# A change to a kernel

A Trainium2 kernel in raw Bass. Each change is traced through the code before it is run; then its result is given, and at the end why.

## The inputs

From the reference program:

~~~python
kernel_name = 'mk_conv_preact_d2_conv_nhwc768_r4_aff2fd'
~~~

The reference program's inputs, by name, type and shape:

~~~text
x: float32 [1, 16, 16, 192]
L0_conv_wq: float32 [192, 192]
L0_conv_bq: float32 [192]
L0_conv_wk: float32 [192, 192]
L0_conv_bk: float32 [192]
L0_conv_wv: float32 [192, 192]
L0_conv_bv: float32 [192]
L0_conv_wo: float32 [192, 192]
L0_conv_bo: float32 [192]
L0_conv_rel_pos_h: float32 [31, 16]
L0_conv_rel_pos_w: float32 [31, 16]
L1_conv_W_qkv: float32 [576, 192]
L1_conv_b_qkv: float32 [576]
L1_conv_A_q: float32 [4, 192]
L1_conv_B_q: float32 [192, 4]
L1_conv_A_v: float32 [4, 192]
L1_conv_B_v: float32 [192, 4]
L1_conv_rel_h: float32 [31, 16]
L1_conv_rel_w: float32 [31, 16]
L1_conv_W_proj: float32 [192, 192]
L1_conv_b_proj: float32 [192]
~~~

## The kernel

This version passes the check below. Parts that the changes do not touch are left out, as marked.

~~~python
from contextlib import ExitStack
import concourse.bass as bass
from concourse import mybir
F32 = mybir.dt.float32
F32R = mybir.dt.float32r
ALU = mybir.AluOpType
ACT = mybir.ActivationFunctionType
AX = mybir.AxisListType
LAYERS = 2
P = 128
HW = 16
T = HW * HW
TT = T // P
C = 192
CH = 96
NC = C // CH
NH = 12
D = C // NH
G4 = 4
NG = NH // G4
PAIRS = NH // 2
GROUP = C // 32
R = 2 * HW - 1
RANK = 4
EPS = 1e-5
# ... lines 26 to 33 stand in the diff
            return ctx.enter_context(nc.sbuf_tensor(name, shape, dt))
        def sem(name):
            return ctx.enter_context(nc.semaphore(name))
# ... lines 37 to 43 stand in the diff
        onehot = sb("onehot", [P, HW, HW])
        head_mask = sb("head_mask", [P, G4])
        pick_q = sb("pick_q", [P, G4, P], F32R)
        pick_k = sb("pick_k", [P, G4, 64], F32R)
        pick_rh = sb("pick_rh", [P, G4, P], F32R)
# ... lines 49 to 68 stand in the diff
        warm = sb("warm", [1, 1])
        gmean = sb("gmean", [CH, LAYERS, NC])
        ev = sb("ev", [CH, LAYERS, NC])
        vare = sb("vare", [CH, LAYERS, NC])
        rstd = sb("rstd", [CH, LAYERS, NC])
        xn = sb("xn", [CH + 1, NC, T])
        zq = sb("zq", [P, NG, T], F32R)
        zk = sb("zk", [P, NG, T], F32R)
        va = sb("va", [P, TT, NH, VW])
        rr_hi = sb("rr_hi", [P, NG, T], F32R)
        rr_lo = sb("rr_lo", [P, NG, T], F32R)
        qs = sb("qs", [P, NH, T], F32R)
        ks = sb("ks", [P, NH, T], F32R)
        nm = sb("nm", [P, PAIRS, 2, TT])
        nmhl = sb("nmhl", [P, PAIRS, TT, 2, 2], F32R)
        nmt = sb("nmt", [4, PAIRS, T], F32R)
        pt = sb("pt", [P, PAIRS, 2, TT, T])
        ot = sb("ot", [P, NG, T])
        rinv = sb("rinv", [P, NG, TT, G4])
        on = sb("on", [P, TT, C])
# ... lines 89 to 119 stand in the diff
        K_BANK = [0, 1, 2, 3, 0, 1]
        Q_BANK = [2, 3, 7, 4, 5, 6]
        S_BANK = [0, 1]
        ST_BANK = [2, 4]
# ... lines 124 to 164 stand in the diff
            sp.wait_ge(stored, 16)
        def rel_src(which, half):
            v = ps[0:64, REL_BANK + 2 * which + half, 0:8 * NG * HW]
            if which == 0:
                return v.rearrange("p (h g w) -> p g h w", g=NG, w=HW)
            return v.rearrange("p (w g h) -> p g h w", g=NG, h=HW)
        def rel_dst(tile, which, half):
            v = tile[64 * which:64 * which + 64, :, :].rearrange("p g (h w) -> p g h w", w=HW)
            return v[:, :, 8 * half:8 * half + 8, :] if which == 0 else v[:, :, :, 8 * half:8 * half + 8]
        def chunk_rows(which, g):
            m = 64 * (g + NG * which)
            return ps[m % P:m % P + 64, m // P, 0:T]
        @block.gpsimd
        def _(pool):
            def inverse_deviation(l):
                pool.wait_ge(var_sb, l + 1)
                pool.tensor_tensor(rstd[:, l, :], vare[:, l, :], pow_exp[:, :],
                                   ALU.pow).then_inc(rstd_sb, 1)
            pool.memset(ident[:, :], 0.0).then_inc(zeroed, 1)
            pool.wait_ge(zeroed, 1)
# ... lines 185 to 218 stand in the diff
            inverse_deviation(1)
        @block.scalar
# ... lines 221 to 236 stand in the diff
            copy(ident_r[:, :], ident[:, :]).then_inc(made_ident_r, 1)
# ... lines 238 to 254 stand in the diff
                act.wait_ge(ksel_ps, PAIRS * l + p + 1)
                copy(ks[0:64, 2 * p:2 * p + 2, :].rearrange("p a t -> p (a t)"),
                     ps[0:64, K_BANK[p], :]).then_inc(ks_act, 1)
            def query_tiles(l, p):
                act.wait_ge(qsel_ps, PAIRS * l + p + 1)
                copy(qs[:, 2 * p:2 * p + 2, :].rearrange("p a t -> p (a t)"),
                     ps[:, Q_BANK[p], :]).then_inc(qs_act, 1)
            def max_rows(l, p):
                act.wait_ge(nmt_ps, PAIRS * l + p + 1)
                copy(nmt[:, p, :], ps[0:4, NM_BANK, 0:T]).then_inc(nmt_sb, 1)
            def probabilities(l, p):
                act.wait_ge(st_ps, PAIRS * l + p + 1)
                act.activation(pt[:, p, :, :, :].rearrange("p a k t -> p a (k t)"),
                               ps[:, ST_BANK[p % 2]:ST_BANK[p % 2] + 2, :], ACT.Exp,
# ... lines 269 to 281 stand in the diff
                        copy((zq, zk)[which][0:64, g, :], chunk_rows(which, g)).then_inc(z_hi, 1)
                    if l == 0:
                        key_onehots(2 * which)
                        key_onehots(2 * which + 1)
                for which in range(2):
                    for half in range(2):
                        act.wait_ge(rel_ps, 4 * l + 2 * which + half + 1)
                        copy(rel_dst(rr_hi, which, half), rel_src(which, half)).then_inc(rr_hi_sb, 1)
                    if which == 0:
                        key_tiles(l, 0)
                        key_tiles(l, 2)
# ... lines 293 to 299 left out
                    if p == 0:
                        max_rows(l, 1)
                    probabilities(l, p)
                    if p + 2 < PAIRS:
                        max_rows(l, p + 2)
                for kc in range(2):
                    act.wait_ge(ont_ps, 2 * l + kc + 1)
                    copy(ont[0:ON_ROWS[kc], kc, :],
                         ps[0:ON_ROWS[kc], ONT_BANK[kc], 0:T]).then_inc(ont_sb, 1)
            act.wait_ge(y_ps, NC + 1)
            copy(res[:, 0, :], ps[:, Y_BANK, 0:C]).then_inc(res_act, 1)
# ... lines 311 to 318 stand in the diff
            dve.memset(pick_rl[:, :, 0:96].bitcast(F32), 0.0).then_inc(pick_zero, 1)
            dve.wait_ge(made_ident, 1)
            dve.tensor_reduce(head_mask[:, :], ident[:, :].rearrange("p (s j c) -> p j s c", s=2, j=G4),
                              AX.XY, ALU.add).then_inc(made_mask, 1)
            dve.wait_ge(made_gavg, 1)
            dve.tensor_tensor(gdev[:, :], ident[0:CH, 0:CH], gavg[:, :], ALU.subtract).then_inc(made_gdev, 1)
            def key_tiles(l, p):
                dve.wait_ge(ksel_ps, PAIRS * l + p + 1)
                dve.tensor_copy(ks[0:64, 2 * p:2 * p + 2, :].rearrange("p a t -> p (a t)"),
                                ps[0:64, K_BANK[p], :]).then_inc(ks_dve, 1)
            def normalise(l, g):
                dve.wait_ge(oq_ps, NG * l + g + 1)
                q = ps[:, O_BANK[g], T:2 * T].rearrange("p (t j d) -> p t j d", t=TT, j=G4)
                dve.reciprocal(rinv[:, g, :, :], q[:, :, :, D]).then_inc(ri_sb, 1)
                dve.wait_ge(ri_sb, NG * l + g + 1)
                dve.tensor_tensor(
                    on[:, :, 64 * g:64 * g + 64].rearrange("p t (j d) -> p t j d", d=D), q[:, :, :, 0:D],
                    rinv[:, g, :, :].unsqueeze(3).to_broadcast([P, TT, G4, D]), ALU.mult).then_inc(on_sb, 1)
            def query_tiles(l, p):
                dve.wait_ge(qsel_ps, PAIRS * l + p + 1)
                dve.tensor_copy(qs[:, 2 * p:2 * p + 2, :].rearrange("p a t -> p (a t)"),
                                ps[:, Q_BANK[p], :]).then_inc(qs_dve, 1)
            def maxima(l, p):
                for a in range(2):
                    dve.wait_ge(s_ps, NH * l + 2 * p + a + 1)
                    dve.tensor_reduce(nm[:, p, a, :], ps[:, S_BANK[a], :].rearrange("p (t k) -> p t k", k=T),
                                      AX.X, ALU.max, negate=True).then_inc(max_sb, 1)
                by_tile = nm[:, p, :, :].rearrange("p a t -> p t a")
                dve.wait_ge(max_sb, NH * l + 2 * p + 2)
                dve.tensor_copy(nmhl[:, p, :, :, 0], by_tile).then_inc(nm_hi, 1)
                dve.wait_ge(nm_hi, PAIRS * l + p + 1)
                dve.tensor_tensor(nmhl[:, p, :, :, 1], by_tile, nmhl[:, p, :, :, 0].bitcast(F32),
                                  ALU.subtract).then_inc(nm_lo, 1)
            def out_columns(l, n):
                g, r0, r1 = ((0, 0, P), (1, 0, P), (2, 0, 64), (2, 64, P))[n]
                dve.wait_ge(o_ps, 4 * l + n + 1)
# ... lines 355 to 362 stand in the diff
                dve.wait_ge(bn, 4 * l + 4)
                dve.wait_ge(gn_ps, 2 * l + 1)
                for ic in range(NC):
                    dev = ps[0:CH, GN_BANK[l], 2 + ic:3 + ic]
                    dve.scalar_tensor_tensor(out=ev[:, l, ic:ic + 1], in0=dev, scalar=dev,
                                             in1=mv[:, l, ic, 1:2],
                                             op0=ALU.mult, op1=ALU.add).then_inc(ev_sb, 1)
                dve.tensor_copy(gmean[:, l, :], ps[0:CH, GN_BANK[l], 0:2]).then_inc(mean_sb, 1)
                dve.wait_ge(gn_ps, 2 * l + 2)
# ... lines 372 to 378 stand in the diff
                                      rstd[:, l, ic:ic + 1], ALU.subtract, ALU.mult).then_inc(xn_sb, 1)
# ... lines 380 to 386 stand in the diff
                    for k in range(LAYERS):
                        dve.wait_ge(rello_sb, k + 1)
                        for part, half in enumerate((rel_hi, rel_lo)):
                            dve.tensor_tensor(
                                table[k][:, part, :, :, :].rearrange("p s r j -> p (s r) j"),
                                half[:, k, :].bitcast(F32).unsqueeze(2).to_broadcast([P, 2 * R, G4]),
                                head_mask[:, :].unsqueeze(1).to_broadcast([P, 2 * R, G4]),
                                ALU.mult).then_inc(tab_sb, 1)
                for which in range(2):
                    for g in range(NG):
                        z = (zq, zk)[which]
                        dve.wait_ge(z_hi, 6 * l + NG * which + g + 1)
                        dve.tensor_tensor(z[64:P, g, :], chunk_rows(which, g), z[0:64, g, :].bitcast(F32),
                                          ALU.subtract).then_inc(z_lo, 1)
                dve.wait_ge(v_ps, l + 1)
                dve.tensor_copy(va[:, :, :, 0:D], ps[:, V_BANK, 0:TT * C].rearrange(
                    "p (t h d) -> p t h d", t=TT, d=D)).then_inc(v_sb, 1)
                for which in range(2):
                    for half in range(2):
                        n = 4 * l + 2 * which + half + 1
                        dve.wait_ge(rr_hi_sb, n)
                        dve.tensor_tensor(rel_dst(rr_lo, which, half), rel_src(which, half),
                                          rel_dst(rr_hi, which, half).bitcast(F32),
                                          ALU.subtract).then_inc(rr_lo_sb, 1)
                    if which == 0:
                        key_tiles(l, 1)
                    else:
                        key_tiles(l, 3)
                        key_tiles(l, 5)
                query_tiles(l, 1)
# ... lines 417 to 437 stand in the diff
            dve.tensor_copy(res[:, 1, :], ps[:, Y_BANK + 1, 0:C]).then_inc(res_dve, 1)
        @block.tensor
        def _(pe):
            mm = pe.matmul
            def keep_busy(l, n):
# ... lines 443 to 464 stand in the diff
                pe.wait_ge(made_gdev, 1)
                mm(ps[0:CH, GN_BANK[l], 0:2], gavg[:, :], mv[:, l, :, 0], start=True, stop=True)
                mm(ps[0:CH, GN_BANK[l], 2:4], gdev[:, :], mv[:, l, :, 0], start=True,
                   stop=True).then_inc(gn_ps, 1)
            def group_variance(l):
# ... lines 470 to 478 stand in the diff
                else:
                    pe.wait_ge(ks_dve, len(K_DVE) * l + K_DVE.index(p) + 1)
            def queries_out(l, p):
                if p in Q_ACT:
                    pe.wait_ge(qs_act, len(Q_ACT) * l + Q_ACT.index(p) + 1)
                else:
                    pe.wait_ge(qs_dve, len(Q_DVE) * l + Q_DVE.index(p) + 1)
            def query_rows(l, p):
                if Q_BANK[p] < 4:
                    keys_out(l, K_BANK.index(Q_BANK[p]))
                else:
                    pe.wait_ge(rr_lo_sb, 4 * l + 4)
                for a in range(2):
                    h = 2 * p + a
                    mm(ps[:, Q_BANK[p], a * T:(a + 1) * T], pick_q[:, h % G4, :], zq[:, h // G4, :],
                       start=(a == 0), stop=False, skip_group_check=True)
            def relative_rows(l, p):
                for part, (pick, rr, split) in enumerate(((pick_rh, rr_hi, rr_hi_sb), (pick_rl, rr_lo, rr_lo_sb))):
                    pe.wait_ge(split, 4 * l + 4)
                    for a in range(2):
                        h = 2 * p + a
                        last = mm(ps[:, Q_BANK[p], a * T:(a + 1) * T], pick[:, h % G4, :], rr[:, h // G4, :],
                                  start=False, stop=(part == 1), skip_group_check=True)
                last.then_inc(qsel_ps, 1)
# ... lines 503 to 505 left out
            def scores(l, p):
# ... lines 507 to 511 left out
                for a in range(2):
                    if p >= 1:
                        pe.wait_ge(max_sb, NH * l + 2 * p + a - 1)
                    for t in range(TT):
                        last = mm(ps[:, S_BANK[a], t * T:(t + 1) * T],
                                  qs[:, 2 * p + a, t * P:(t + 1) * P], ks[:, 2 * p + a, :],
                                  start=True, stop=True)
                    last.then_inc(s_ps, 1)
            def scores_t(l, p):
# ... lines 521 to 526 left out
                for a in range(2):
                    for t in range(TT):
                        mm(ps[:, ST_BANK[p % 2] + a, t * T:(t + 1) * T],
                           ks[:, 2 * p + a, t * P:(t + 1) * P], qs[:, 2 * p + a, :],
                           start=(t == 0), stop=False, skip_group_check=True)
            def turn_max(l, p):
# ... lines 533 to 537 left out
                pe.wait_ge(nm_lo, PAIRS * l + p + 1)
                for t in range(TT):
                    last = mm(ps[0:4, NM_BANK, t * P:(t + 1) * P],
                              nmhl[:, p, t, :, :].rearrange("p a s -> p (a s)"), ident_r[:, :],
                              start=True, stop=True)
                last.then_inc(nmt_ps, 1)
            def add_max(l, p):
                if l == 0 and p == 0:
                    pe.wait_ge(made_ones4, 1)
                pe.wait_ge(nmt_sb, PAIRS * l + p + 1)
                for a in range(2):
                    for t in range(TT):
                        last = mm(ps[:, ST_BANK[p % 2] + a, t * T:(t + 1) * T], ones4[:, a, :], nmt[:, p, :],
                                  start=False, stop=True, skip_group_check=True)
                last.then_inc(st_ps, 1)
            def probs_v(l, n):
                g, heads = ((0, (0, 1, 2, 3)), (1, (0, 1, 2, 3)), (2, (0, 1)), (2, (2, 3)))[n]
                if n == 0:
                    queries_out(l, Q_BANK.index(O_BANK[0]))
                    pe.wait_ge(v_sb, l + 1)
                    pe.wait_ge(made_va, 1)
                elif n == 1:
                    pe.wait_ge(on_sb, NG * l + 1)
                elif n == 2:
                    pe.wait_ge(max_sb, NH * l + NH)
                pe.wait_ge(p_sb, PAIRS * l + (2, 4, 5, 6)[n])
                for t in range(TT):
                    for j in heads:
                        last = mm(ps[32 * j:32 * j + 32, O_BANK[g], 0:T], va[:, t, G4 * g + j, :],
                                  pt[:, 2 * g + j // 2, j % 2, t, :], start=(t == 0), stop=(t == TT - 1))
                last.then_inc(o_ps, 1)
            def turn_out(l, g):
                pe.wait_ge(ot_sb, 4 * l + (1, 2, 4)[g])
                for t in range(TT):
                    last = pe.transpose(ps[:, O_BANK[g], T + t * P:T + (t + 1) * P],
                                        ot[:, g, t * P:(t + 1) * P], ident[:, :])
                last.then_inc(oq_ps, 1)
            def turn_on(l, kc):
                pe.wait_ge(on_sb, NG * l + 2 + kc)
                for t in range(TT):
                    last = pe.transpose(ps[0:ON_ROWS[kc], ONT_BANK[kc], t * P:(t + 1) * P],
                                        on[:, t, kc * P:kc * P + ON_ROWS[kc]], ident[:, :])
# ... lines 580 to 595 stand in the diff
                if l == 0:
                    return mm(ps[0:CH, Y_BANK + m, 0:T], wout[0][0:k, kc, m * CH:(m + 1) * CH],
                              ont[0:k, kc, :], start=False, stop=(kc == 1), skip_group_check=True)
# ... lines 599 to 681 stand in the diff
                        if which == 0:
                            moving = zq[:, :, i * HW:(i + 1) * HW]
                        else:
                            moving = zq[:, :, :].rearrange("p g (h w) -> p g h w", w=HW)[:, :, :, i]
                        b, c = REL_BANK + 2 * which + i // 8, (i % 8) * NG * HW
                        for part in range(2):
                            last = mm(ps[0:64, b, c:c + NG * HW],
                                      table[l][:, part, which, HW - 1 - i:2 * HW - 1 - i, :].rearrange(
                                          "p r j -> p (r j)"), moving, start=(part == 0), stop=(part == 1))
                        if i % 8 == 7:
                            last.then_inc(rel_ps, 1)
                    for p in ((0, 1, 2), (3, 4, 5))[which]:
                        if p == 0:
                            pe.wait_ge(made_pick, 2)
# ... lines 696 to 699 left out
                        for a in range(2):
                            h = 2 * p + a
                            last = mm(ps[0:64, K_BANK[p], a * T:(a + 1) * T], pick_k[:, h % G4, :],
                                      zk[:, h // G4, :], start=True, stop=True)
                        last.then_inc(ksel_ps, 1)
                pe.wait_ge(pick_zero, 4)
                pe.wait_ge(made_pick, 6)
# ... lines 707 to 721 left out
                for p in range(PAIRS):
                    if p + 1 < PAIRS:
                        scores_t(l, p + 1)
                    if p + 3 < PAIRS:
                        scores(l, p + 3)
                    if p + 2 < PAIRS:
                        turn_max(l, p + 2)
                    if p + 1 < PAIRS:
                        add_max(l, p + 1)
                    if p in (2, 4):
                        probs_v(l, p // 2 - 1)
                    if p == 5:
# ... lines 734 to 773 stand in the diff
    attention_layers(nc, *args)
    r = _run(nc, [arrays], core_ids=[0])
    return r.results[0]["out_0_dram"]
~~~

## The check

Each version is built for the chip and then run in the instruction-level simulator with its race detector on. The run must end, and the outputs must be finite and agree with the reference within bounds. A version can fail by a data race, a semaphore race, a deadlock, NaN or inf, wrong values, a read of memory that it has not written, or a refusal by the build. The simulator fills memory that was never written with NaN and refuses most reads of bytes that still belong to an earlier tile. The race detector takes semaphore waits and drains, with what follows from them, as order. Queue order serves between TensorE's matmuls and transposes, except in the row-tile case below; on another engine it does not order a compute instruction's write after an earlier compute instruction's read, whatever the distance. It also counts as data races, when nothing orders them, two engines on one PSUM bank and 32-partition quadrant, reads included; two matmuls from different row tiles of one tiling mode into one bank and quadrant; and two Pool instructions in which different Q7 cores both read or both write the same 16 partitions, the cores being counted from each operand's start partition. A wait on an engine's compute instruction covers its earlier compute instructions. Most reads of SBUF or PSUM bytes last written under another tensor's name are refused, padding included.

## Change 1, to the kernel above

~~~diff
--- before.py
+++ after.py
@@ -26,8 +26,7 @@
 SCALE = [float(D) ** 0.5, float(D) ** -0.5]
 LORA_SCALE = 1.0 / RANK
 VW = 32
-def attention_layers(nc, x, wq, bq, wk, bk, wv, bv, wo, bo, rel_h0, rel_w0,
-                     w_qkv, b_qkv, a_q, b_q, a_v, b_v, rel_h1, rel_w1, w_proj, b_proj, out):
+def attention_layers(nc, x, w_in0, w_out0, w_in1, w_out1, lora, rel, out):
     ctx = ExitStack()
     with ctx:
         def sb(name, shape, dt=F32):
@@ -37,7 +36,6 @@
         ident = sb("ident", [P, P])
         ident_r = sb("ident_r", [P, P], F32R)
         busy = sb("busy", [P, T], mybir.dt.bfloat16)
-        anti = sb("anti", [R, R])
         gavg = sb("gavg", [CH, CH])
         gdev = sb("gdev", [CH, CH])
         pow_exp = sb("pow_exp", [CH, NC])
@@ -49,20 +47,13 @@
         pick_rl = sb("pick_rl", [P, G4, P], F32R)
         ones4_raw = sb("ones4_raw", [4, 2, P])
         ones4 = sb("ones4", [4, 2, P], F32R)
-        wqk = [sb(f"wqk{l}", [CH + 1, NC, 2 * C]) for l in range(LAYERS)]
-        wvv = [sb(f"wvv{l}", [CH + 1, NC, C]) for l in range(LAYERS)]
+        win = [sb(f"win{l}", [CH + 1, NC, 3 * C]) for l in range(LAYERS)]
         wout = [sb(f"wout{l}", [P, 2, C]) for l in range(LAYERS)]
-        wraw = sb("wraw", [CH, 6, C])
-        wpraw = sb("wpraw", [CH, NC, C])
-        lora_a = sb("lora_a", [RANK, 2, C])
-        lora_b = sb("lora_b", [CH, 2, NC, RANK])
-        lora_bt = sb("lora_bt", [RANK, 2, C])
-        rel_raw = sb("rel_raw", [R, 4, D])
-        rel_rep = sb("rel_rep", [R, 4, 8, D])
+        lora_ab = sb("lora_ab", [RANK, 4, C])
+        rel_raw = sb("rel_raw", [P, LAYERS, 2 * R])
         rel_hi = sb("rel_hi", [P, LAYERS, 2 * R], F32R)
         rel_lo = sb("rel_lo", [P, LAYERS, 2 * R], F32R)
         table = [sb(f"table{l}", [P, 2, 2, R, G4], F32R) for l in range(LAYERS)]
-        xin = sb("xin", [P, TT, C])
         xt = [sb(f"xt{l}", [CH, NC, T]) for l in range(LAYERS)]
         stats = sb("stats", [CH, LAYERS, NC, 6])
         mv = sb("mv", [CH, LAYERS, NC, 2])
@@ -89,31 +80,28 @@
         ont = sb("ont", [P, 2, T])
         res = sb("res", [P, TT, C])
         ps = ctx.enter_context(nc.psum_tensor("ps", [P, 8, 512], F32))
-        ld_x, ld_wqk, ld_wv, ld_rel, ld_wo, ld_qkv = (sem(n) for n in (
-            "ld_x", "ld_wqk", "ld_wv", "ld_rel", "ld_wo", "ld_qkv"))
-        ld_b1, ld_lora, ld_proj, ld_bproj, stored = (sem(n) for n in (
-            "ld_b1", "ld_lora", "ld_proj", "ld_bproj", "stored"))
-        zeroed, made_ident, made_anti, made_gavg, made_ones4, made_xones, made_va = (sem(n) for n in (
-            "zeroed", "made_ident", "made_anti", "made_gavg", "made_ones4", "made_xones", "made_va"))
-        made_gdev, made_mask, made_pick, made_rep = (sem(n) for n in (
-            "made_gdev", "made_mask", "made_pick", "made_rep"))
+        ld_x, ld_rel, ld_win, ld_wout, ld_lora, stored = (sem(n) for n in (
+            "ld_x", "ld_rel", "ld_win", "ld_wout", "ld_lora", "stored"))
+        zeroed, made_ident, made_gavg, made_ones4, made_ones, made_va = (sem(n) for n in (
+            "zeroed", "made_ident", "made_gavg", "made_ones4", "made_ones", "made_va"))
+        made_gdev, made_mask, made_pick = (sem(n) for n in ("made_gdev", "made_mask", "made_pick"))
         pick_zero, made_keys, made_ident_r, made_busy = (sem(n) for n in (
             "pick_zero", "made_keys", "made_ident_r", "made_busy"))
-        (xt_ps, tab_ps, gn_ps, qk_ps, v_ps, rel_ps, ksel_ps, qsel_ps, s_ps, st_ps, nmt_ps, o_ps,
-         oq_ps, ont_ps, y_ps, bt_ps, wt_ps, wpt_ps) = (sem(n) for n in (
-            "xt_ps", "tab_ps", "gn_ps", "qk_ps", "v_ps", "rel_ps", "ksel_ps", "qsel_ps", "s_ps",
-            "st_ps", "nmt_ps", "o_ps", "oq_ps", "ont_ps", "y_ps", "bt_ps", "wt_ps", "wpt_ps"))
+        (gn_ps, qk_ps, v_ps, rel_ps, ksel_ps, qsel_ps, s_ps, st_ps, nmt_ps, o_ps, oq_ps, ont_ps,
+         y_ps, lora_ps) = (sem(n) for n in (
+            "gn_ps", "qk_ps", "v_ps", "rel_ps", "ksel_ps", "qsel_ps", "s_ps", "st_ps", "nmt_ps",
+            "o_ps", "oq_ps", "ont_ps", "y_ps", "lora_ps"))
         (warmed, xt_sb, relhi_sb, z_hi, rr_hi_sb, ks_act, qs_act, nmt_sb, p_sb, ont_sb,
-         wv_sb, wpt_sb, res_act) = (sem(n) for n in (
+         res_act) = (sem(n) for n in (
             "warmed", "xt_sb", "relhi_sb", "z_hi", "rr_hi_sb", "ks_act", "qs_act", "nmt_sb", "p_sb",
-            "ont_sb", "wv_sb", "wpt_sb", "res_act"))
+            "ont_sb", "res_act"))
         (rello_sb, tab_sb, bn, var_sb, ev_sb, mean_sb, xn_sb, z_lo, v_sb, rr_lo_sb, ks_dve, qs_dve,
-         max_sb, nm_hi, nm_lo, ot_sb, ri_sb, on_sb, bt_sb, wt_sb, res_dve) = (sem(n) for n in (
+         max_sb, nm_hi, nm_lo, ot_sb, ri_sb, on_sb, wl_sb, res_dve) = (sem(n) for n in (
             "rello_sb", "tab_sb", "bn", "var_sb", "ev_sb", "mean_sb", "xn_sb", "z_lo", "v_sb",
             "rr_lo_sb", "ks_dve", "qs_dve", "max_sb", "nm_hi", "nm_lo", "ot_sb", "ri_sb", "on_sb",
-            "bt_sb", "wt_sb", "res_dve"))
+            "wl_sb", "res_dve"))
         rstd_sb = sem("rstd_sb")
-        X_BANK = [[0, 1], [2, 3]]
+        X_BANK = [2, 3]
         GN_BANK, VAR_BANK = [4, 5], [5, 0]
         V_BANK = 3
         REL_BANK = 4
@@ -124,41 +112,25 @@
         O_BANK, NM_BANK = [6, 6, 1], 7
         ONT_BANK = [7, 4]
         Y_BANK = 2
-        BT_BANK, WQK_BANK, WV_BANK, WP_BANK = 0, 0, 6, 7
-        BUSY_BEFORE_QK = [4, 34]
+        LORA_BANK = 6
+        BUSY_AT_START, BUSY_BEFORE_MEANS, BUSY_BEFORE_VARIANCE, BUSY_BEFORE_QK = 21, [8, 16], 10, 28
         BUSY_BANK = [7, 4]
         K_ACT, K_DVE = (0, 2, 4), (1, 3, 5)
         Q_ACT, Q_DVE = (0, 2, 3, 4, 5), (1,)
         ON_ROWS = [P, C - P]
-        tokens = x.rearrange("b h w c -> (b h w) c").rearrange("(t p) c -> p t c", p=P)
         out_tokens = out.rearrange("b h w c -> (b h w) c").rearrange("(t p) c -> p t c", p=P)
-        def row(v):
-            return v.rearrange("(a n) -> a n", a=1)
-        def chunks(w):
-            return w.rearrange("(k p) n -> p k n", p=CH)
         block = ctx.enter_context(nc.Block())
         @block.sync
         def _(sp):
-            sp.dma_start(xin[:, :, :], tokens).then_inc(ld_x, 16)
-            for n, rel in enumerate((rel_h0, rel_w0, rel_h1, rel_w1)):
-                sp.dma_start(rel_raw[:, n, :], rel).then_inc(ld_rel, 16)
-            sp.dma_start(wqk[0][0:CH, :, 0:C], chunks(wq)).then_inc(ld_wqk, 16)
-            sp.dma_start(wqk[0][0:CH, :, C:2 * C], chunks(wk)).then_inc(ld_wqk, 16)
-            sp.dma_start(wqk[0][CH:CH + 1, 0, 0:C], row(bq)).then_inc(ld_wqk, 16)
-            sp.dma_start(wqk[0][CH:CH + 1, 0, C:2 * C], row(bk)).then_inc(ld_wqk, 16)
-            sp.dma_start(wvv[0][0:CH, :, :], chunks(wv)).then_inc(ld_wv, 16)
-            sp.dma_start(wvv[0][CH:CH + 1, 0, :], row(bv)).then_inc(ld_wv, 16)
-            sp.dma_start(wraw[:, :, :], chunks(w_qkv)).then_inc(ld_qkv, 16)
-            for s, (a, b) in enumerate(((a_q, b_q), (a_v, b_v))):
-                sp.dma_start(lora_a[:, s, :], a).then_inc(ld_lora, 16)
-                sp.dma_start(lora_b[:, s, :, :], chunks(b)).then_inc(ld_lora, 16)
-            sp.dma_start(wout[0][:, 0, :], wo[0:P, :]).then_inc(ld_wo, 16)
-            sp.dma_start(wout[0][0:C - P, 1, :], wo[P:C, :]).then_inc(ld_wo, 16)
-            sp.dma_start(wout[0][C - P:C - P + 1, 1, :], row(bo)).then_inc(ld_wo, 16)
-            sp.dma_start(wpraw[:, :, :], chunks(w_proj)).then_inc(ld_proj, 16)
-            sp.dma_start(wqk[1][CH:CH + 1, 0, :], row(b_qkv)[:, 0:2 * C]).then_inc(ld_b1, 16)
-            sp.dma_start(wvv[1][CH:CH + 1, 0, :], row(b_qkv)[:, 2 * C:3 * C]).then_inc(ld_b1, 16)
-            sp.dma_start(wout[1][C - P:C - P + 1, 1, :], row(b_proj)).then_inc(ld_bproj, 16)
+            sp.dma_start(xt[0][:, :, :], x.rearrange("(k p) t -> p k t", p=CH)).then_inc(ld_x, 16)
+            sp.dma_start(rel_raw[:, :, :], rel).then_inc(ld_rel, 16)
+            for l, (w_in, w_out) in enumerate(((w_in0, w_out0), (w_in1, w_out1))):
+                sp.dma_start(win[l][:, 0, :], w_in[0:CH + 1, :]).then_inc(ld_win, 16)
+                sp.dma_start(win[l][0:CH, 1, :], w_in[CH + 1:C + 1, :]).then_inc(ld_win, 16)
+                if l == 0:
+                    sp.dma_start(lora_ab[:, :, :], lora).then_inc(ld_lora, 16)
+                sp.dma_start(wout[l][:, 0, :], w_out[0:P, :]).then_inc(ld_wout, 16)
+                sp.dma_start(wout[l][0:C - P + 1, 1, :], w_out[P:C + 1, :]).then_inc(ld_wout, 16)
             sp.wait_ge(res_act, 1)
             sp.wait_ge(res_dve, 1)
             sp.dma_start(out_tokens, res[:, :, :]).then_inc(stored, 16)
@@ -185,34 +157,31 @@
             pool.affine_select(out=ident[:, :], in_=ident[:, :], compare_op=ALU.not_equal, fill=1.0,
                                base=0, pattern=[[-1, P]], channel_multiplier=1).then_inc(made_ident, 1)
             pool.memset(gavg[:, :], 1.0 / GROUP).then_inc(zeroed, 1)
-            pool.memset(anti[:, :], 0.0).then_inc(zeroed, 1)
-            pool.wait_ge(zeroed, 3)
-            pool.affine_select(out=anti[:, :], in_=anti[:, :], compare_op=ALU.not_equal, fill=1.0,
-                               base=-(R - 1), pattern=[[1, R]], channel_multiplier=1).then_inc(made_anti, 1)
+            pool.wait_ge(zeroed, 2)
             gv = gavg[:, :].rearrange("p (g k) -> p g k", k=GROUP)
             pool.affine_select(out=gv, in_=gv, compare_op=ALU.is_ge, fill=0.0, base=0,
                                pattern=[[-GROUP, CH // GROUP], [0, GROUP]],
                                channel_multiplier=1).then_inc(zeroed, 1)
-            pool.wait_ge(zeroed, 4)
+            pool.wait_ge(zeroed, 3)
             pool.affine_select(out=gv, in_=gv, compare_op=ALU.is_ge, fill=0.0, base=GROUP - 1,
                                pattern=[[GROUP, CH // GROUP], [0, GROUP]],
                                channel_multiplier=-1).then_inc(made_gavg, 1)
             pool.memset(pow_exp[:, :], -0.5).then_inc(zeroed, 1)
             pool.memset(onehot[:, :, :], 0.0).then_inc(zeroed, 1)
             for n, steps in enumerate(([-1, 0], [0, -1], [-1, 0], [0, -1])):
-                pool.wait_ge(zeroed, 6 + n)
+                pool.wait_ge(zeroed, 5 + n)
                 pool.affine_select(out=onehot[:, :, :], in_=onehot[:, :, :], compare_op=ALU.not_equal,
                                    fill=1.0, base=-(64 + D * n), pattern=[[s_, HW] for s_ in steps],
                                    channel_multiplier=1).then_inc(zeroed, 1)
             inverse_deviation(0)
             pool.memset(va[:, :, :, D:VW], 0.0).then_inc(zeroed, 1)
             pool.memset(ones4_raw[:, :, :], 1.0).then_inc(zeroed, 1)
-            pool.wait_ge(zeroed, 12)
+            pool.wait_ge(zeroed, 11)
             pool.memset(va[:, :, :, D:D + 1], 1.0).then_inc(made_va, 1)
             pool.affine_select(out=ones4_raw[:, :, :], in_=ones4_raw[:, :, :],
                                compare_op=ALU.is_ge, fill=0.0, base=0, pattern=[[-2, 2], [0, P]],
                                channel_multiplier=1).then_inc(zeroed, 1)
-            pool.wait_ge(zeroed, 13)
+            pool.wait_ge(zeroed, 12)
             pool.affine_select(out=ones4[:, :, :], in_=ones4_raw[:, :, :],
                                compare_op=ALU.is_ge, fill=0.0, base=1, pattern=[[2, 2], [0, P]],
                                channel_multiplier=-1).then_inc(made_ones4, 1)
@@ -221,16 +190,11 @@
         def _(act):
             def copy(dst, src, scale=1.0):
                 return act.activation(dst, src, ACT.Copy, scale=scale)
-            def layer_input(l):
+            def layer_input():
                 for ic in range(NC):
-                    act.wait_ge(bn, 4 * l + ic + 1)
-                    copy(xt[l][:, ic, :], ps[0:CH, X_BANK[l][ic], 0:T]).then_inc(xt_sb, 1)
+                    act.wait_ge(bn, 4 + ic + 1)
+                    copy(xt[1][:, ic, :], ps[0:CH, X_BANK[ic], 0:T]).then_inc(xt_sb, 1)
             act.activation(warm[:, :], nc.const_aps.scalar_like(0.0, warm[:, :]), ACT.Exp).then_inc(warmed, 1)
-            layer_input(0)
-            act.wait_ge(ld_rel, 64)
-            for n in range(4):
-                copy(rel_rep[:, n, :, :],
-                     rel_raw[:, n, :].unsqueeze(1).to_broadcast([R, 8, D])).then_inc(made_rep, 1)
             act.wait_ge(made_ident, 1)
             by_head = ident[:, :].rearrange("p (s j c) -> p j s c", s=2, j=G4)
             by_pos = ident[:, :].rearrange("p (k j) -> p j k", j=G4)
@@ -238,17 +202,16 @@
             for n in range(2):
                 copy(pick_k[:, :, :].rearrange("p j (s r c) -> p r j s c", s=2, r=2)[:, n],
                      by_head).then_inc(made_pick, 1)
-            act.wait_ge(tab_ps, 1)
+            act.wait_ge(ld_rel, 16)
             for l in range(LAYERS):
-                copy(rel_hi[:, l, :], ps[:, 3, l * 2 * R:(l + 1) * 2 * R],
-                     scale=1.0 / SCALE[l]).then_inc(relhi_sb, 1)
+                copy(rel_hi[:, l, :], rel_raw[:, l, :], scale=1.0 / SCALE[l]).then_inc(relhi_sb, 1)
             for n in range(2):
                 copy(pick_q[:, :, 0:64].rearrange("p j (r s c) -> p r j s c", s=2, r=2)[:, n],
                      by_head).then_inc(made_pick, 1)
             copy(pick_rh[:, :, 64:96], by_pos).then_inc(made_pick, 1)
             copy(pick_rl[:, :, 96:128], by_pos).then_inc(made_pick, 1)
             def key_onehots(n):
-                act.wait_ge(zeroed, 10)
+                act.wait_ge(zeroed, 9)
                 copy(ks[64:P, 3 * n:3 * n + 3, :], onehot[64:P, :, :].rearrange("p a b -> p (a b)")
                      .unsqueeze(1).to_broadcast([64, 3, T])).then_inc(made_keys, 1)
             def key_tiles(l, p):
@@ -269,13 +232,7 @@
                                scale=SCALE[l]).then_inc(p_sb, 1)
             for l in range(LAYERS):
                 if l == 1:
-                    layer_input(1)
-                    act.wait_ge(wt_ps, 3)
-                    copy(wvv[1][0:CH, :, :].rearrange("p k n -> p (k n)"),
-                         ps[0:CH, WV_BANK, 0:2 * C]).then_inc(wv_sb, 1)
-                    act.wait_ge(wpt_ps, 1)
-                    copy(wout[1][:, 0, :], ps[:, WP_BANK, 0:C]).then_inc(wpt_sb, 1)
-                    copy(wout[1][0:C - P, 1, :], ps[0:C - P, WP_BANK, C:2 * C]).then_inc(wpt_sb, 1)
+                    layer_input()
                 for which in range(2):
                     for g in range(NG):
                         act.wait_ge(qk_ps, 3 * l + (64 * (g + NG * which)) // P + 1)
@@ -311,8 +268,8 @@
         @block.vector
         def _(dve):
             dve.memset(busy[:, :], 0.0).then_inc(made_busy, 1)
-            dve.memset(xn[CH:CH + 1, 0, :], 1.0).then_inc(made_xones, 1)
-            dve.memset(ont[C - P:C - P + 1, 1, :], 1.0).then_inc(made_xones, 1)
+            dve.memset(xn[CH:CH + 1, 0, :], 1.0).then_inc(made_ones, 1)
+            dve.memset(ont[C - P:C - P + 1, 1, :], 1.0).then_inc(made_ones, 1)
             dve.memset(pick_q[:, :, 64:P].bitcast(F32), 0.0).then_inc(pick_zero, 1)
             dve.memset(pick_rh[:, :, 0:64].bitcast(F32), 0.0).then_inc(pick_zero, 1)
             dve.memset(pick_rh[:, :, 96:P].bitcast(F32), 0.0).then_inc(pick_zero, 1)
@@ -355,8 +312,13 @@
                 dve.tensor_copy(ot[r0:r1, g, :], ps[r0:r1, O_BANK[g], 0:T]).then_inc(ot_sb, 1)
             for l in range(LAYERS):
                 for ic in range(NC):
-                    dve.wait_ge((xt_ps, y_ps)[l], ic + 1)
-                    dve.bn_stats(stats[:, l, ic, :], ps[0:CH, X_BANK[l][ic], 0:T]).then_inc(bn, 1)
+                    if l == 0:
+                        dve.wait_ge(ld_x, 16)
+                        source = xt[0][:, ic, :]
+                    else:
+                        dve.wait_ge(y_ps, ic + 1)
+                        source = ps[0:CH, X_BANK[ic], 0:T]
+                    dve.bn_stats(stats[:, l, ic, :], source).then_inc(bn, 1)
                 for ic in range(NC):
                     dve.wait_ge(bn, 4 * l + ic + 1)
                     dve.bn_aggr(mv[:, l, ic, :], stats[:, l, ic, :]).then_inc(bn, 1)
@@ -372,7 +334,8 @@
                 dve.tensor_scalar(vare[:, l, :], ps[0:CH, VAR_BANK[l], 0:2], EPS, None,
                                   ALU.add).then_inc(var_sb, 1)
                 dve.wait_ge(mean_sb, l + 1)
-                dve.wait_ge(xt_sb, NC * l + NC)
+                if l == 1:
+                    dve.wait_ge(xt_sb, NC)
                 dve.wait_ge(rstd_sb, l + 1)
                 for ic in range(NC):
                     dve.tensor_scalar(xn[0:CH, ic, :], xt[l][:, ic, :], gmean[:, l, ic:ic + 1],
@@ -380,7 +343,7 @@
                 if l == 0:
                     dve.wait_ge(relhi_sb, LAYERS)
                     for k in range(LAYERS):
-                        dve.scalar_tensor_tensor(out=rel_lo[:, k, :], in0=ps[:, 3, k * 2 * R:(k + 1) * 2 * R],
+                        dve.scalar_tensor_tensor(out=rel_lo[:, k, :], in0=rel_raw[:, k, :],
                                                  scalar=1.0 / SCALE[k], in1=rel_hi[:, k, :].bitcast(F32),
                                                  op0=ALU.mult, op1=ALU.subtract).then_inc(rello_sb, 1)
                     dve.wait_ge(made_mask, 1)
@@ -417,21 +380,18 @@
                 for p in range(PAIRS):
                     maxima(l, p)
                 out_columns(l, 0)
-                if l == 0:
-                    dve.wait_ge(bt_ps, 1)
-                    dve.tensor_scalar(lora_bt[:, :, :].rearrange("p a n -> p (a n)"),
-                                      ps[0:RANK, BT_BANK, 0:2 * C], LORA_SCALE, None,
-                                      ALU.mult).then_inc(bt_sb, 1)
                 normalise(l, 0)
                 out_columns(l, 1)
-                if l == 0:
-                    dve.wait_ge(wt_ps, 1)
-                    dve.tensor_copy(wqk[1][0:CH, 0, :], ps[0:CH, WQK_BANK, 0:2 * C]).then_inc(wt_sb, 1)
                 normalise(l, 1)
                 out_columns(l, 2)
                 if l == 0:
-                    dve.wait_ge(wt_ps, 2)
-                    dve.tensor_copy(wqk[1][0:CH, 1, :], ps[0:CH, WQK_BANK, 0:2 * C]).then_inc(wt_sb, 1)
+                    dve.wait_ge(ld_win, 64)
+                    for s in range(2):
+                        dve.wait_ge(lora_ps, s + 1)
+                        cols = win[1][0:CH, :, 2 * s * C:(2 * s + 1) * C]
+                        dve.scalar_tensor_tensor(
+                            out=cols, in0=ps[0:CH, LORA_BANK + s, 0:2 * C].rearrange("p (k n) -> p k n", k=NC),
+                            scalar=LORA_SCALE, in1=cols, op0=ALU.mult, op1=ALU.add).then_inc(wl_sb, 1)
                 out_columns(l, 3)
                 normalise(l, 2)
             dve.wait_ge(y_ps, NC + 2)
@@ -443,22 +403,7 @@
                 for _ in range(n):
                     mm(ps[:, BUSY_BANK[l], 0:P], busy[:, 0:P], busy[:, 0:P], start=True, stop=True)
             pe.wait_ge(made_busy, 1)
-            keep_busy(0, 20)
-            pe.wait_ge(ld_x, 16)
-            pe.wait_ge(made_ident, 1)
-            for ic in range(NC):
-                for t in range(TT):
-                    last = pe.transpose(ps[0:CH, ic, t * P:(t + 1) * P], xin[:, t, ic * CH:(ic + 1) * CH],
-                                        ident[:, :])
-                last.then_inc(xt_ps, 1)
-            keep_busy(0, 7)
-            def relative_tables():
-                pe.wait_ge(made_anti, 1)
-                pe.wait_ge(made_rep, 4)
-                for n in range(4):
-                    last = mm(ps[:, 3, n * R:(n + 1) * R], rel_rep[:, n, :, :].rearrange("r b c -> r (b c)"),
-                              anti[:, :], start=True, stop=True)
-                last.then_inc(tab_ps, 1)
+            keep_busy(0, BUSY_AT_START)
             def group_means(l):
                 pe.wait_ge(bn, 4 * l + 4)
                 pe.wait_ge(made_gavg, 1)
@@ -470,9 +415,6 @@
                 pe.wait_ge(ev_sb, 2 * l + 2)
                 mm(ps[0:CH, VAR_BANK[l], 0:2], gavg[:, :], ev[:, l, :], start=True,
                    stop=True).then_inc(gn_ps, 1)
-            def turn(dst, src, first, last):
-                return mm(dst, src, ident[0:CH, 0:CH], start=first, stop=last, is_transpose=True,
-                          skip_group_check=True)
             def keys_out(l, p):
                 if p in K_ACT:
                     pe.wait_ge(ks_act, len(K_ACT) * l + K_ACT.index(p) + 1)
@@ -580,16 +522,16 @@
                 last.then_inc(ont_ps, 1)
             def residual(l):
                 pe.wait_ge(p_sb, PAIRS * l + PAIRS - 1)
-                pe.wait_ge(xt_sb, NC * l + NC)
+                if l == 1:
+                    pe.wait_ge(xt_sb, NC)
                 for m in range(2):
-                    for n in range(2):
-                        if l == 0:
-                            mm(ps[0:CH, Y_BANK + m, n * P:(n + 1) * P], xin[:, n, m * CH:(m + 1) * CH],
-                               ident[:, :], start=(n == 0), stop=False, is_transpose=True,
-                               skip_group_check=True)
-                        else:
-                            mm(ps[:, Y_BANK + m, n * CH:(n + 1) * CH], xt[1][:, n, m * P:(m + 1) * P],
-                               ident[0:CH, 0:CH], start=(n == 0), stop=False, is_transpose=True,
+                    if l == 0:
+                        mm(ps[0:CH, Y_BANK + m, 0:T], ident[0:CH, 0:CH], xt[0][:, m, :], start=True,
+                           stop=False, skip_group_check=True)
+                    else:
+                        for ic in range(NC):
+                            mm(ps[:, Y_BANK + m, ic * CH:(ic + 1) * CH], xt[1][:, ic, m * P:(m + 1) * P],
+                               ident[0:CH, 0:CH], start=(ic == 0), stop=False, is_transpose=True,
                                skip_group_check=True)
             def output_product(l, kc, m):
                 k = ON_ROWS[kc] + kc
@@ -599,83 +541,41 @@
                 return mm(ps[:, Y_BANK + m, 0:C], ont[0:k, kc, m * P:(m + 1) * P],
                           wout[1][0:k, kc, :], start=False, stop=(kc == 1), skip_group_check=True)
             def lora_columns():
-                pe.wait_ge(ld_lora, 64)
-                pe.wait_ge(max_sb, NH)
+                pe.wait_ge(ld_lora, 16)
+                pe.wait_ge(on_sb, 2)
                 for s in range(2):
-                    for k in range(NC):
-                        last = pe.transpose(ps[0:RANK, BT_BANK, s * C + k * CH:s * C + (k + 1) * CH],
-                                            lora_b[:, s, k, :], ident[0:CH, 0:CH])
-                last.then_inc(bt_ps, 1)
-            def qk_weights(ic):
-                pe.wait_ge(ld_qkv, 16)
-                pe.wait_ge(bt_sb, 1)
-                if ic == 1:
-                    pe.wait_ge(wt_sb, 1)
-                for b in range(4):
-                    turn(ps[0:CH, WQK_BANK, b * CH:(b + 1) * CH], wraw[:, b, ic * CH:(ic + 1) * CH],
-                         b == 0, b == 3)
-                mm(ps[0:CH, WQK_BANK, 0:C], lora_a[:, 0, ic * CH:(ic + 1) * CH], lora_bt[:, 0, :],
-                   start=False, stop=True, skip_group_check=True).then_inc(wt_ps, 1)
-            def v_weights():
-                pe.wait_ge(on_sb, NG)
-                for ic in range(NC):
-                    for b in range(2):
-                        turn(ps[0:CH, WV_BANK, ic * C + b * CH:ic * C + (b + 1) * CH],
-                             wraw[:, 4 + b, ic * CH:(ic + 1) * CH], ic + b == 0, ic + b == 2)
-                for ic in range(NC):
-                    last = mm(ps[0:CH, WV_BANK, ic * C:(ic + 1) * C], lora_a[:, 1, ic * CH:(ic + 1) * CH],
-                              lora_bt[:, 1, :], start=False, stop=True, skip_group_check=True)
-                last.then_inc(wt_ps, 1)
-            def out_weights():
-                pe.wait_ge(ld_proj, 16)
-                pe.wait_ge(ont_sb, 1)
-                for b in range(NC):
-                    pe.transpose(ps[:, WP_BANK, b * CH:(b + 1) * CH], wpraw[:, b, 0:P], ident[0:CH, 0:CH])
-                    last = pe.transpose(ps[0:C - P, WP_BANK, C + b * CH:C + (b + 1) * CH], wpraw[:, b, P:C],
-                                        ident[0:CH, 0:CH])
-                last.then_inc(wpt_ps, 1)
+                    for ic in range(NC):
+                        last = mm(ps[0:CH, LORA_BANK + s, ic * C:(ic + 1) * C],
+                                  lora_ab[:, s, ic * CH:(ic + 1) * CH], lora_ab[:, 2 + s, :],
+                                  start=True, stop=True)
+                    last.then_inc(lora_ps, 1)
             for l in range(LAYERS):
+                keep_busy(l, BUSY_BEFORE_MEANS[l])
+                group_means(l)
+                keep_busy(l, BUSY_BEFORE_VARIANCE)
+                group_variance(l)
+                keep_busy(l, BUSY_BEFORE_QK)
+                pe.wait_ge(xn_sb, 2 * l + 1)
+                pe.wait_ge(made_ones, 2)
+                pe.wait_ge(ld_win, 32 * (l + 1))
                 if l == 1:
-                    v_weights()
-                group_means(l)
-                if l == 0:
-                    keep_busy(0, 5)
-                else:
-                    out_weights()
-                group_variance(l)
-                if l == 0:
-                    relative_tables()
-                keep_busy(l, BUSY_BEFORE_QK[l])
-                pe.wait_ge(xn_sb, 2 * l + 1)
-                if l == 0:
-                    pe.wait_ge(made_xones, 2)
-                    pe.wait_ge(ld_wqk, 64)
-                else:
-                    pe.wait_ge(ld_b1, 32)
-                    pe.wait_ge(wt_sb, 2)
-                for ic, rows in enumerate((CH + 1, CH)):
+                    pe.wait_ge(wl_sb, 2)
+                for ic, m in ((0, 0), (0, 1), (1, 0), (1, 1), (0, 2), (1, 2)):
+                    if (ic, m) == (1, 0):
+                        pe.wait_ge(xn_sb, 2 * l + 2)
+                    rows = CH + 1 - ic
+                    last = mm(ps[:, m, 0:T], win[l][0:rows, ic, m * P:(m + 1) * P], xn[0:rows, ic, :],
+                              start=(ic == 0), stop=(ic == 1))
                     if ic == 1:
-                        pe.wait_ge(xn_sb, 2 * l + 2)
-                    for m in range(3):
-                        last = mm(ps[:, m, 0:T], wqk[l][0:rows, ic, m * P:(m + 1) * P], xn[0:rows, ic, :],
-                                  start=(ic == 0), stop=(ic == 1))
-                        if ic == 1:
-                            last.then_inc(qk_ps, 1)
-                if l == 0:
-                    pe.wait_ge(ld_wv, 32)
-                    pe.wait_ge(rello_sb, LAYERS)
-                else:
-                    pe.wait_ge(wv_sb, 1)
+                        last.then_inc(qk_ps, 1)
                 for t in range(TT):
-                    mm(ps[:, V_BANK, t * C:(t + 1) * C], xn[:, 0, t * P:(t + 1) * P], wvv[l][:, 0, :],
-                       start=True, stop=False)
+                    mm(ps[:, V_BANK, t * C:(t + 1) * C], xn[:, 0, t * P:(t + 1) * P],
+                       win[l][:, 0, 2 * C:3 * C], start=True, stop=False)
                     last = mm(ps[:, V_BANK, t * C:(t + 1) * C], xn[0:CH, 1, t * P:(t + 1) * P],
-                              wvv[l][0:CH, 1, :], start=False, stop=True)
+                              win[l][0:CH, 1, 2 * C:3 * C], start=False, stop=True)
                 last.then_inc(v_ps, 1)
                 if l == 0:
                     pe.wait_ge(tab_sb, 4)
-                else:
-                    pe.wait_ge(wpt_sb, 2)
                 pe.wait_ge(z_lo, 6 * l + NG)
                 for which in range(2):
                     for i in range(HW):
@@ -734,40 +634,46 @@
                         probs_v(l, 2)
                     if p in (3, 5):
                         turn_out(l, (p - 3) // 2)
-                    if l == 0:
-                        if p == 3:
-                            lora_columns()
-                        if p >= 4:
-                            qk_weights(p - 4)
                 residual(l)
                 probs_v(l, 3)
                 turn_on(l, 0)
                 turn_out(l, 2)
-                if l == 0:
-                    pe.wait_ge(ld_wo, 48)
-                else:
-                    pe.wait_ge(ld_bproj, 16)
-                    pe.wait_ge(wpt_sb, 2)
+                pe.wait_ge(ld_wout, 32 * (l + 1))
                 pe.wait_ge(ont_sb, 2 * l + 1)
                 for m in range(2):
                     output_product(l, 0, m)
                 turn_on(l, 1)
+                if l == 0:
+                    lora_columns()
                 pe.wait_ge(ont_sb, 2 * l + 2)
                 for m in range(2):
                     output_product(l, 1, m).then_inc(y_ps, 1)
-_INS = ["x", "L0_conv_wq", "L0_conv_bq", "L0_conv_wk", "L0_conv_bk", "L0_conv_wv", "L0_conv_bv", "L0_conv_wo",
-        "L0_conv_bo", "L0_conv_rel_pos_h", "L0_conv_rel_pos_w", "L1_conv_W_qkv", "L1_conv_b_qkv", "L1_conv_A_q",
-        "L1_conv_B_q", "L1_conv_A_v", "L1_conv_B_v", "L1_conv_rel_h", "L1_conv_rel_w", "L1_conv_W_proj",
-        "L1_conv_b_proj"]
 def kernel(**inputs):
     import numpy as _np
     import concourse.bacc as _bacc
     from concourse import mybir as _mybir
     from concourse.bass_utils import run_bass_kernel_spmd as _run
     nc = _bacc.Bacc("TRN2", target_bir_lowering=False, num_devices=1)
+    w = {name: _np.asarray(a) for name, a in inputs.items()}
+    def with_bias(row, weights, bias):
+        return _np.insert(weights, row, bias, axis=0)
+    def columns(rel):
+        return _np.tile(rel[::-1].T, (P // D, 1))
+    packed = {
+        "x": w["x"].reshape(T, C).T,
+        "w_in0": with_bias(CH, _np.concatenate([w[f"L0_conv_w{n}"] for n in "qkv"], axis=1),
+                           _np.concatenate([w[f"L0_conv_b{n}"] for n in "qkv"])),
+        "w_out0": with_bias(C, w["L0_conv_wo"], w["L0_conv_bo"]),
+        "w_in1": with_bias(CH, w["L1_conv_W_qkv"].T, w["L1_conv_b_qkv"]),
+        "w_out1": with_bias(C, w["L1_conv_W_proj"].T, w["L1_conv_b_proj"]),
+        "lora": _np.stack([w["L1_conv_A_q"], w["L1_conv_A_v"], w["L1_conv_B_q"].T, w["L1_conv_B_v"].T], axis=1),
+        "rel": _np.concatenate([columns(w[n]) for n in ("L0_conv_rel_pos_h", "L0_conv_rel_pos_w",
+                                                        "L1_conv_rel_h", "L1_conv_rel_w")], axis=1)
+        .reshape(P, LAYERS, 2 * R),
+    }
     arrays, args = {}, []
-    for name in _INS:
-        a = _np.ascontiguousarray(inputs[name])
+    for name, a in packed.items():
+        a = _np.ascontiguousarray(a)
         arrays[f"in_{name}_dram"] = a
         args.append(nc.dram_tensor(f"in_{name}_dram", a.shape, _mybir.dt.from_np(a.dtype), kind="ExternalInput").ap())
     args.append(nc.dram_tensor("out_0_dram", (1, HW, HW, C), F32, kind="ExternalOutput").ap())
~~~

### Trace

1. The diff, hunk by hunk.
 - Signature and tiles: `anti`, `wqk`, `wvv`, `wraw`, `wpraw`, `lora_a/b/bt`, `rel_rep`, `xin` go. `win`, `lora_ab`, and `rel_raw` as [128, 2, 62] arrive.
 - Semaphores: `ld_win`, `ld_wout`, `lora_ps`, `wl_sb` and `made_ones` arrive. `X_BANK = [2, 3]`, `LORA_BANK = 6`.
 - SP: loads of packed inputs.
 - Pool: `anti` goes, `zeroed` thresholds fall by one.
 - ACT: layer 0 input copy, `made_rep` and the layer 1 weight copies go. `rel_hi` comes from `rel_raw`.
 - DVE: layer 0 `bn_stats` from SBUF; `rel_lo` from `rel_raw`; the two LoRA updates into `win[1]`.
 - PE: transposes go; projection order changes; residual 0 is an identity matmul; `lora_columns` uses banks 6 and 7.
 - Host: packing.

2. Pool counts of `zeroed`. ident memset 1; gavg memset 2, `wait_ge(zeroed, 2)`; first gavg select 3, wait 3; pow_exp 4, onehot memset 5; loop waits 5, 6, 7, 8 and ends at 9. The va and ones4_raw memsets give 10 and 11, wait 11; the select gives 12, wait 12. `key_onehots` waits 9, the last onehot select. `inverse_deviation(0)` reads pow_exp (count 4) after the wait for 8. All agree.

3. Loads. `ld_x` is one DMA of [96, 2, 256] from x as (192, 256): 16. `ld_rel` 16. `ld_win` has two DMAs per layer, so 32 and 64; `ld_wout` likewise. Is `wait_ge(ld_win, 32)` at l=0 ambiguous, with four DMAs on one semaphore? The Trainium skill's DMA page says that when two DMAs in flight share one semaphore, a wait for the earlier one's count can pass on the later one's early increments. Here layer 1's DMAs are issued without any wait after layer 0's. At l=0, `pe.wait_ge(ld_win, 32 * (l + 1))` asks for 32 out of a possible 64. Increments from layer 1's DMAs can meet it while a layer 0 DMA is unfinished. The same holds for `pe.wait_ge(ld_wout, 32 * (l + 1))` at l=0.
 The shapes help the danger: `win[l][:, 0, :]` has 97 partitions, a prime, so k = 1 and 15 increments are posted at once. `win[l][0:CH, 1, :]` has 96, so k = 16. Before the change each semaphore was awaited at its total: `ld_wqk` 64 for four DMAs, `ld_wv` 32 for two, `ld_rel` 64, `ld_wo` 48, `ld_lora` 64, `ld_b1` 32. None was awaited at a partial sum. This is a new pattern, and the check names a semaphore race as a wait that different increments can meet.

4. Does anything order layer 1's DMAs after PE's wait at 32? SP issues, in order, x, rel, w_in0 part 0, part 1, lora, w_out0 two parts, w_in1 two parts, w_out1 two parts. SP's first wait is `sp.wait_ge(res_act, 1)`, after all of them. So at PE's wait for 32, four increments of 16 are unordered with it. Queue order on SP does not close this, since completion is not FIFO per issuing engine by the DMA page. The wait at 32 is not closed by any printed line.

5. Layer 0 statistics. DVE `bn_stats(stats[:, 0, ic, :], xt[0][:, ic, :])` after `ld_x` 16, on [96, 256]. Then `bn_aggr` waits ic + 1. `group_means(0)` waits bn 4. `xn` reads `xt[0]` on DVE, which itself waited on `ld_x`. Fine; residual on PE reads `xt[0]` after `p_sb` 5, which follows from that chain. `xt_sb` now counts only layer 1, total 2, awaited at NC = 2.

6. ACT `layer_input()` waits bn 5 + ic, i.e. 5 and 6, as the layer 1 `bn_stats` complete; it reads banks 2 and 3 where `Y_BANK + m` wrote. DVE's `bn_stats` for ic=1 reads bank 3 while ACT reads bank 2: different banks.

7. rel. `copy(rel_hi[:, l, :], rel_raw[:, l, :], ...)` after `ld_rel` 16. DVE reads `rel_raw` after `relhi_sb` 2, an ACT instruction after that wait, so the load is ordered. Its two SBUF inputs both start at partition 0. Host `columns` gives rel[::-1].T tiled 8 times: [128, 31], replacing anti times the 8-fold replica. The widths 4 × 31 reshape to [128, 2, 62]. Values match.

8. PE projections. Order (0,0),(0,1),(1,0),(1,1),(0,2),(1,2) into banks 0, 1, 2; each bank has start at ic=0 and stop at ic=1, `qk_ps` reaches 3. rows 97 then 96. Bank 3 held relative tables before; now only V. At l=1 bank 2 and 3 were read by bn_stats and the ACT copies; `xn_sb` 3 follows DVE's `xt_sb` wait, so both are done. Bank 0 is `VAR_BANK[1]`, read by the `vare` op before `xn`. `made_ones` 2 is fine. Removed `pe.wait_ge(rello_sb, LAYERS)` guarded bank 3 reads, now gone; `tab_sb` 4 covers the tables. The first PE use of `ident` at layer 0 was behind `made_ident`; now `gavg` follows it by `made_gavg`, a later Pool instruction.

9. LoRA. `lora_columns` at the end of layer 0: waits `on_sb` 2, writes banks 6 and 7. Bank 6 was O for g=0 and 1, read by normalise 0 and 1; closed by `on_sb` 2. Bank 7 is `ONT_BANK[0]` and `NM_BANK`; ACT's copy of ont kc=0 is covered by `ont_sb` 1, awaited before `output_product(l, 0, m)`, earlier on PE. DVE order: the LoRA updates stand before `out_columns(0, 3)` and `normalise(0, 2)`. DVE thus waits for `lora_ps` 1 before `out_columns(l, 3)`.
 On PE, `lora_columns` comes after `turn_out(l, 2)`, which waits `pe.wait_ge(ot_sb, 4 * l + (1, 2, 4)[g])`, that is `ot_sb` 4. The fourth `ot_sb` comes from `out_columns(0, 3)`.

10. Is that a cycle? DVE: out_columns(0,2) raises `ot_sb` to 3; next `wait_ge(ld_win, 64)` passes; then `wait_ge(lora_ps, 1)` blocks until PE runs `lora_columns`. PE: residual(0), `probs_v(0, 3)`, `turn_on(0, 0)`, then `turn_out(0, 2)` waiting for `ot_sb` 4. `turn_on(0, 0)` needs `on_sb` 2, which is met. `ot_sb` is 3 and rises only by DVE's `out_columns(0, 3)`, which stands behind the `lora_ps` wait. Both queues are in order, and no other line raises either semaphore. The old code's updates at this point waited `wt_ps` 2, which `qk_weights(1)` at p == 5 posted before `turn_out(l, 2)`; the new producer moved later while the consumer stayed. The hang occurs on every schedule.

11. Other places, briefly. The update's value (A.T times B.T, scaled, added to W.T columns 0..191 for q and 384..575 for v) is sound, with one PSUM input. Residual 0 with start=True over 256 columns per bank is sound.

12. Weighing. Two faults stand. The partial waits on `ld_win` at 32 and `ld_wout` at 32 can be met by several DMAs' increments, a semaphore race the detector could report early, as PE reaches the `ld_win` wait in layer 0's projections. The wait cycle between `dve.wait_ge(lora_ps, s + 1)` and `pe.wait_ge(ot_sb, 4)` is certain on every schedule and stops the run. The semaphore race depends on whether the detector treats same-queue increments as distinct. The forecast is a deadlock, with the semaphore race as the main alternative.

Verdict before the run: it deadlocks (chance of passing: 2 in 100).

### Result

The version failed with a semaphore race.

~~~text
SemaphoreRace: PE (I-609) waits for semaphore $102 ld_win >= 32, which can be met by SP (I-54) (incremented it to 16), SP (I-55) (incremented it to 32) and also by SP (I-59) (incremented it to 48), SP (I-60) (incremented it to 64): on hardware the wait may pass after either.
~~~

## Trying a fix

Steps 3 and 4 found this race: PE's wait for `ld_win` 32 can be met by I-54 and I-55 or by I-59 and I-60. Each layer needs its own semaphores, `ld_wout` likewise. Step 10's cycle, hidden so far, needs the LoRA updates after `normalise(l, 2)`.

~~~diff
--- before.py
+++ after.py
@@ -81,6 +81,7 @@
         res = sb("res", [P, TT, C])
         ps = ctx.enter_context(nc.psum_tensor("ps", [P, 8, 512], F32))
-        ld_x, ld_rel, ld_win, ld_wout, ld_lora, stored = (sem(n) for n in (
-            "ld_x", "ld_rel", "ld_win", "ld_wout", "ld_lora", "stored"))
+        ld_x, ld_rel, ld_lora, stored = (sem(n) for n in ("ld_x", "ld_rel", "ld_lora", "stored"))
+        ld_win = [sem(f"ld_win{l}") for l in range(LAYERS)]
+        ld_wout = [sem(f"ld_wout{l}") for l in range(LAYERS)]
         zeroed, made_ident, made_gavg, made_ones4, made_ones, made_va = (sem(n) for n in (
             "zeroed", "made_ident", "made_gavg", "made_ones4", "made_ones", "made_va"))
@@ -126,10 +127,10 @@
             sp.dma_start(rel_raw[:, :, :], rel).then_inc(ld_rel, 16)
             for l, (w_in, w_out) in enumerate(((w_in0, w_out0), (w_in1, w_out1))):
-                sp.dma_start(win[l][:, 0, :], w_in[0:CH + 1, :]).then_inc(ld_win, 16)
-                sp.dma_start(win[l][0:CH, 1, :], w_in[CH + 1:C + 1, :]).then_inc(ld_win, 16)
+                sp.dma_start(win[l][:, 0, :], w_in[0:CH + 1, :]).then_inc(ld_win[l], 16)
+                sp.dma_start(win[l][0:CH, 1, :], w_in[CH + 1:C + 1, :]).then_inc(ld_win[l], 16)
                 if l == 0:
                     sp.dma_start(lora_ab[:, :, :], lora).then_inc(ld_lora, 16)
-                sp.dma_start(wout[l][:, 0, :], w_out[0:P, :]).then_inc(ld_wout, 16)
-                sp.dma_start(wout[l][0:C - P + 1, 1, :], w_out[P:C + 1, :]).then_inc(ld_wout, 16)
+                sp.dma_start(wout[l][:, 0, :], w_out[0:P, :]).then_inc(ld_wout[l], 16)
+                sp.dma_start(wout[l][0:C - P + 1, 1, :], w_out[P:C + 1, :]).then_inc(ld_wout[l], 16)
             sp.wait_ge(res_act, 1)
             sp.wait_ge(res_dve, 1)
@@ -385,6 +386,8 @@
                 normalise(l, 1)
                 out_columns(l, 2)
+                out_columns(l, 3)
+                normalise(l, 2)
                 if l == 0:
-                    dve.wait_ge(ld_win, 64)
+                    dve.wait_ge(ld_win[1], 32)
                     for s in range(2):
                         dve.wait_ge(lora_ps, s + 1)
@@ -393,6 +396,4 @@
                             out=cols, in0=ps[0:CH, LORA_BANK + s, 0:2 * C].rearrange("p (k n) -> p k n", k=NC),
                             scalar=LORA_SCALE, in1=cols, op0=ALU.mult, op1=ALU.add).then_inc(wl_sb, 1)
-                out_columns(l, 3)
-                normalise(l, 2)
             dve.wait_ge(y_ps, NC + 2)
             dve.tensor_copy(res[:, 1, :], ps[:, Y_BANK + 1, 0:C]).then_inc(res_dve, 1)
@@ -558,5 +559,5 @@
                 pe.wait_ge(xn_sb, 2 * l + 1)
                 pe.wait_ge(made_ones, 2)
-                pe.wait_ge(ld_win, 32 * (l + 1))
+                pe.wait_ge(ld_win[l], 32)
                 if l == 1:
                     pe.wait_ge(wl_sb, 2)
@@ -639,5 +640,5 @@
                 turn_on(l, 0)
                 turn_out(l, 2)
-                pe.wait_ge(ld_wout, 32 * (l + 1))
+                pe.wait_ge(ld_wout[l], 32)
                 pe.wait_ge(ont_sb, 2 * l + 1)
                 for m in range(2):
~~~

Each load semaphore now receives two increments of 16 and is awaited only at 32, its total. DVE raises `ot_sb` to 4 and `on_sb` to 3 before it waits for `lora_ps`, so PE reaches `lora_columns`. Banks 6 and 7 are free then, and `wl_sb` 2 guards their reuse in layer 1. What remains is the risk of a further fault in the packed inputs or the left-out lines, which looks small. Chance of passing: 88 in 100.

The patched version passed the check.

The run confirms that the patched version passes; it was not run on a chip. The patch cures the race. The `ld_wout` split and the DVE move were not tested alone, so the cycle stays derived from code. The LoRA updates give up their place before `out_columns(l, 3)`. "Each load semaphore now receives two increments" holds for `ld_win[l]` and `ld_wout[l]`; `ld_x`, `ld_rel` and `ld_lora` each receive one.

## Why change 1 failed

The rule comes from the skill's DMA page: only a full count shows that data has landed. On a chip (not run), with k = 1 for both 97-partition loads, the first `win[0]` load posts 15, the second can add 15, and layer 1's first load posts 15: 45 passes 32 with none of the first load's data landed. Before the change, waits at each semaphore's total protected these loads.

The trace in hindsight. Steps 3 and 4 reached the reported fault, with the right wait and increments. Step 12 went wrong: "The semaphore race depends on whether the detector treats same-queue increments as distinct." Step 4 had already closed that doubt: completion is not FIFO per issuing engine, and no wait or drain on SP separates the two layers' loads. Step 3 also misquotes: the check lists a semaphore race but does not name it as "a wait that different increments can meet"; that meaning comes from the message. The race therefore holds on every schedule, as the deadlock does. Place then decides: the `ld_win` wait stands before layer 0's projections, while the cycle lies at that layer's end, so the race is met first. Step 8's "now only V" holds for the projections alone: `K_BANK[3]`, `Q_BANK[1]`, `ST_BANK[0] + 1` and `Y_BANK + 1` name bank 3 as well; the result does not turn on it.

In the patched version the DVE block stands after `normalise(l, 2)`. A move behind `out_columns(l, 3)` alone would not do: `turn_on(l, 1)` comes before `lora_columns()` on PE and needs `on_sb` 3, which `normalise(0, 2)` gives.

To carry over. When loads are regrouped onto one semaphore, compare each wait with the total of all DMAs that may be in flight on it: a wait for a partial sum does not show which load landed, unless the loads that it does not count are ordered after the wait or after the loads that it counts. When a certain race and a certain deadlock are found, and the racing wait stands before the cycle on the same engine, the race is met first.
